# A change to a kernel

A Trainium2 kernel in Tile. Each change is traced through the code before it is run; then its result is given, and at the end why.

## The inputs

The reference program's inputs, by name, type and shape:

~~~text
x: float32 [32, 64, 512]
cond_2048: float32 [32, 512]
L0_cond_W_ih: float32 [512, 1536]
L0_cond_W_hh: float32 [512, 1536]
L0_cond_b_ih: float32 [1536]
L0_cond_b_hh: float32 [1536]
L0_attn_gamma: float32 [512]
L0_attn_Wq: float32 [512, 2048]
L0_attn_Wkv: float32 [512, 256]
L0_attn_Wo: float32 [2048, 512]
L0_cond2_coupling: float32 [512, 512]
L0_cond2_bias: float32 [512]
L0_ffn_w_gate: float32 [1408, 512]
L0_ffn_w_up: float32 [1408, 512]
L0_ffn_w_down: float32 [512, 1408]
L0_ffn_up_reorder_index: int32 [512]
L0_ffn_down_reorder_index: int32 [1408]
~~~

## The kernel

This version passes the check below. Parts that the changes do not touch are left out, as marked.

~~~python
import heapq
import itertools
from contextlib import ExitStack
import concourse.bass as bass
import concourse.tile as tile
from concourse import mybir
from concourse._compat import with_exitstack
F16 = mybir.dt.float16
F32 = mybir.dt.float32
BF16 = mybir.dt.bfloat16
I32 = mybir.dt.int32
AF = mybir.ActivationFunctionType
ALU = mybir.AluOpType
AX = mybir.AxisListType
PSUM = bass.MemoryType.PSUM
DRAM = bass.MemoryType.DRAM
P = 128
NB = 32
TB = 8
NT = NB * TB
D = 512
KC = D // P
H = 16
FF = 1408
FC = FF // P
WS = 256.0
IWS = 1.0 / WS
DT, EPS_F, ALPHA, BETA, CLAMP = 0.01, 0.08, 0.7, 0.8, 20.0
EXPO = 0x7F800000
FLOOR8 = 2.0**-6
ROUND8 = 1.5 * 2.0**20
class Plan:
    LAG = {"PE": 200.0, "V": 145.0, "S": 170.0, "G": 160.0, "SY": 0.0}
    OWN = {"PE": 0.0, "V": 130.0, "S": 145.0, "G": 105.0, "SY": 0.0}
    GROUP = 260.0
    TURNS = 8
    def __init__(self, tc):
        self.tc, self.ops, self.wr, self.rd, self.psum = tc, [], {}, {}, {}
        self.masks = {}
        self.group = None
    def region(self, ap):
        dims, size = ap.ap, ap.nbytes() // ap.size()
        key = (ap.tensor.name, ap.offset, dims, size)
        if key not in self.masks:
# ... lines 45 to 61 left out
    def touch(self, i, ap, wr, pre):
# ... lines 63 to 85 left out
        else:
            readers.setdefault(r, []).append(i)
    def add(self, eng, cost, call, out, ins, late=0.0, more=()):
        g = self.group
        if eng == "PE" and g and self.ops and self.ops[-1] is g and g["eng"] == "PE" and g["out"] == out.tensor.name \
# ... lines 91 to 104 left out
        op["pre"].discard(i)
    def place(self, pre, post, key):
        ops = self.ops
        wait = [len(p) for p in pre]
        ready, begin = [0.0] * len(ops), [0.0] * len(ops)
        soon = {e: [] for e in self.LAG}
# ... lines 111 to 116 left out
        for _ in ops:
# ... lines 118 to 131 left out
    def order(self):
# ... lines 133 to 135 left out
        for i in reversed(range(n)):
            o = ops[i]
            tail[i] += o["cost"]
            for j in o["pre"]:
                q = ops[j]
                lag = q["late"] + (self.OWN if q["eng"] == o["eng"] else self.LAG)[q["eng"]]
                pre[i].append((j, lag))
                post[j].append((i, lag))
                tail[j] = max(tail[j], tail[i] + lag)
        key, best = [-t for t in tail], None
        for _ in range(self.TURNS):
            end, begin, done = self.place(pre, post, key)
            if best is None or end < best[0]:
                best = end, begin, done
            key = [-(begin[i] + ops[i]["cost"]) for i in range(n)]
            back, begin, _ = self.place(post, pre, key)
            key = [-(begin[i] + ops[i]["cost"]) for i in range(n)]
        for o, t in zip(ops, best[1]):
            o["t"] = t
        return best[2]
    def run(self):
        with self.tc.manual_schedule():
            for i in self.order():
                for fn, a, kw in self.ops[i]["calls"]:
                    fn(*a, **kw)
class Space:
    def __init__(self, tile):
        self.base, self.pos, self.tags = tile, 0, {}
    def view(self, at, shape, dt):
        size = 2 if dt in (F16, BF16) else 4
        n = 1
        for d in shape[1:]:
            n *= d
        v = (self.base if dt == F32 else self.base.bitcast(dt))[:shape[0], at // size:at // size + n]
        names = "abcdef"[:len(shape) - 1]
        return v.rearrange(f"p ({' '.join(names)}) -> p {' '.join(names)}", **dict(zip(names, shape[1:]))), n * size
    def tile(self, shape, dt, name, tag=None, bufs=1):
        if tag is None or tag not in self.tags:
            at = []
            for _ in range(bufs):
                at.append(self.pos)
                self.pos += -(-self.view(0, shape, dt)[1] // 32) * 32
            assert self.pos <= 4 * self.base.shape[1], (name, self.pos)
            if tag is None:
                return self.view(at[0], shape, dt)[0]
            self.tags[tag] = [0, at, self.pos - at[-1]]
        t = self.tags[tag]
        t[0] += 1
        v, n = self.view(t[1][t[0] % len(t[1])], shape, dt)
        assert n <= t[2], name
        return v
class Engine:
    def __init__(self, plan, key, real):
        self.plan, self.key, self.real = plan, key, real
    def __getattr__(self, name):
        fn, key, plan = getattr(self.real, name), self.key, self.plan
        def call(out, *args, **kw):
            more = [kw["accum_out"]] if "accum_out" in kw else []
            ins = [getattr(a, "ap", a) if isinstance(a, bass.IndirectOffsetOnAxis) else a
                   for a in (*args, *(v for k, v in kw.items() if k != "accum_out"))]
            ins = [a for a in ins if isinstance(a, bass.AP)]
            n = out.size() // out.shape[0]
            late = 0.0
            if key == "PE":
                cost = max(25.0, 0.4375 * n)
                if ins[0].dtype == F32:
                    cost = max(213.0, 4 * cost)
                    cost = 4 * 0.4375 * max(n, 128)
            elif key == "V":
                n = max(n, ins[0].size() // ins[0].shape[0]) if ins else n
                sb = out.space != PSUM and all(a.space != PSUM for a in ins)
                cost = 68.0 + n * (6.5 if name == "reciprocal" else
                                   0.52 if sb and name in ("tensor_scalar", "tensor_copy", "memset") else 1.04)
                if any(a.size() == a.shape[0] for a in ins[1:]):
                    cost += 61.0
            elif key == "S":
                cost = (51.0 if ins[0].space == PSUM else 94.0) + 0.833 * n + (93.0 if len(ins) > 1 else 0.0)
            elif key == "G":
                if "dma" in name:
                    cost, late = 1040.0, 3000.0
                else:
                    cost = 148.0 + n * (2.1 if name == "tensor_tensor" else 0.94)
            else:
                cost, late = 560.0, 1600.0 + out.nbytes() / 150.0
            plan.add(key, cost, (fn, (out, *args), kw), out, ins, late, more)
        return call
@with_exitstack
def fused(ctx: ExitStack, tc: tile.TileContext, x, cond, wih, whh, bih, bhh, gamma,
# ... lines 224 to 226 left out
    V, S, G, PE, SY = (Engine(plan, k, e) for k, e in (
        ("V", nc.vector), ("S", nc.scalar), ("G", nc.gpsimd), ("PE", nc.tensor), ("SY", nc.sync)))
    NBLK = T // TB
    a_half = 0.5 * DT
    kS = a_half * IWS
    sb = ctx.enter_context(tc.tile_pool(name="sb", bufs=1))
    dram = ctx.enter_context(tc.tile_pool(name="dram", bufs=1, space=DRAM))
    psum = ctx.enter_context(tc.tile_pool(name="psum", bufs=1, space=PSUM))
    def block(name, size):
        return sb.tile([P, size // 4], F32, name=name)
    per = Space(block("per", 15 * 1024 + 128))
    keep = Space(block("keep", 28 * 1024))
    b_in, b_rec, b_att, b_mix = block("in", 32 * 1024 + 1024), block("rec", 33 * 1024 + 768), \
        block("att", 53 * 1024 + 256), block("mix", 45 * 1024 - 512)
    s_in, s_wo = Space(b_in), Space(b_in)
    s_rec, s_ffw = Space(b_rec), Space(b_rec)
    s_st, s_att = Space(b_att), Space(b_att)
    pa, pb = Space(b_mix), Space(b_mix)
    banks = [Space(psum.tile([P, 512], F32, name=f"bank{j}")) for j in range(8)]
    def psb_tile(j, shape=(P, 512), dt=F32):
        return banks[j].view(0, shape, dt)[0]
    nb, nbanks = [0], [2]
    def bank(shape=(P, 512), dt=F32):
        nb[0] += 1
        return psb_tile((6, 7, 5)[nb[0] % nbanks[0]], shape, dt)
    id32 = per.tile([P, P], F32, name="id32")
    id16 = per.tile([P, P], F16, name="id16")
    avg = per.tile([P, P], F32, name="avg")
    ones = per.tile([P, P], F32, name="ones")
    nhalf = per.tile([P, 2], F32, name="nhalf")
    cos_s = per.tile([P, T], F32, name="cos_s")
    sin_s = per.tile([P, T], F32, name="sin_s")
    mrow = per.tile([TB, P], BF16, name="mrow")
    mcol = per.tile([TB, 8, TB], BF16, name="mcol")
    gam = per.tile([P, KC], F32, name="gam")
    gam_s = per.tile([P, KC], F32, name="gam_s")
    def constants():
        SY.dma_start(id32, ident)
        S.copy(id16, id32)
        V.memset(avg, 1.0 / D)
        V.memset(ones, 1.0)
# ... lines 268 to 270 left out
        for dst, src, tag in ((mrow, rows, "mr"), (mcol.rearrange("p j t -> p (j t)"), mask, "mc")):
            st = s_st.tile([TB, P], F32, tag=tag, name=tag, bufs=1)
            sv = st[:, :src.shape[1]]
            SY.dma_start(sv, src)
            V.tensor_copy(dst, sv)
        SY.dma_start(gam, gamma)
        V.tensor_scalar(gam_s, gam, WS, None, ALU.mult)
    xn_d = [dram.tile([P, 2, KC, NT], F16, name=f"xn_d{n}") for n in range(NBLK)]
    x1_d = [dram.tile([P, KC, NT], F32, name=f"x1_d{n}") for n in range(NBLK)]
    v_d = [dram.tile([NT, 2, P], F16, name=f"v_d{n}") for n in range(NBLK)]
    wq_d = [dram.tile([P, KC, 2, P], F16, name=f"wq_d{h}") for h in range(H)]
    wgu_d = dram.tile([P, KC, 2, FF], F16, name="wgu_d")
    wdn_d = dram.tile([P, FC, D], F16, name="wdn_d")
    wo_d = [dram.tile([P, 2, D], F16, name=f"wo_d{h}") for h in range(H)]
    wsc = per.tile([P, 3, FC], F32, name="wsc")
    wsd = per.tile([P, KC], F32, name="wsd")
    umask = per.tile([P, KC], F32, name="umask")
    wkv_s = per.tile([P, KC, 2, 2 * P], F16, name="wkv_s")
    cpl = per.tile([P, KC, 2, D], F16, name="cpl")
    def split_w(dst, src, width, scale):
        for c0 in range(0, width, 1024):
            w = min(1024, width - c0)
            st = s_st.tile([P, 1024], F32, tag="wst", name="wst", bufs=6)
            SY.dma_start(st[:, :w], src[:, c0:c0 + w])
            hi, lo = dst[:, 0, c0:c0 + w], dst[:, 1, c0:c0 + w]
            S.activation(hi, st[:, :w], AF.Copy, scale=scale)
            V.scalar_tensor_tensor(lo, st[:, :w], scale, hi, ALU.mult, ALU.subtract)
    def quant(y, tmp, dst, e1, e2):
        V.tensor_scalar(tmp.bitcast(I32), y.bitcast(I32), EXPO, None, ALU.bitwise_and)
        V.tensor_scalar(tmp, tmp, FLOOR8, ROUND8, ALU.max, ALU.mult)
        e1.tensor_tensor(y, y, tmp, ALU.add)
        e2.tensor_tensor(dst, y, tmp, ALU.subtract)
    wih_s = s_in.tile([P, KC, 2, 3 * D], F16, name="wih_s")
    whh_s = s_rec.tile([P, KC, 2, 3 * D], F16, name="whh_s")
    brow = s_st.tile([1, 4, D], F32, name="brow")
    SY.dma_start(brow[:, 0:3, :], bih.rearrange("(o g d) -> o g d", o=1, g=3))
    SY.dma_start(brow[:, 3, :], bhh.rearrange("(o g d) -> o g d", o=1, g=3)[:, 2, :])
    brow2 = s_st.tile([1, 2, D], F32, name="brow2")
    SY.dma_start(brow2, bhh.rearrange("(o g d) -> o g d", o=1, g=3)[:, 0:2, :])
    V.tensor_tensor(brow[:, 0:2, :], brow[:, 0:2, :], brow2, ALU.add)
    bhl = pa.tile([2, 4, D], F16, name="bhl")
    blo = s_st.tile([1, 4, D], F16, name="blo")
# ... lines 313 to 315 left out
    one2 = s_rec.tile([2, P], F16, name="one2")
    V.memset(one2, 1.0)
    h0 = s_rec.tile([P, KC, NB], F32, name="h0")
    SY.dma_start(h0, cond.rearrange("(k p) b -> p k b", p=P))
    def load_x(n):
        xt = s_in.tile([P, KC, NT], F32, tag="xt", name="xt", bufs=1)
        SY.dma_start(xt, x[:, n * TB:(n + 1) * TB, :].rearrange("(k p) t b -> p k (t b)", p=P))
        xs = s_in.tile([P, KC, 2, NT], F16, tag="xs", name="xs", bufs=1)
        for k in range(KC):
            S.copy(xs[:, k, 0, :], xt[:, k, :])
            G.tensor_tensor(xs[:, k, 1, :], xt[:, k, :], xs[:, k, 0, :], ALU.subtract)
        return xs
    ST = 2 * NB
    def gates_in(q, xs):
        t0 = (q % 4) * ST
        pr = psb_tile(q % 2, (P, KC, 2, 2, NB))
        pz = psb_tile(2 + q % 2, (P, KC, 2, 2, NB))
        pn = psb_tile(5, (P, KC, ST))
        for g, out in ((0, lambda m: pr[:, m, :, 0, :]), (2, lambda m: pn[:, m, :]), (1, lambda m: pz[:, m, :, 0, :])):
            for m in range(KC):
                c = (g * KC + m) * P
                PE.matmul(out(m), bhl[:, g, m * P:(m + 1) * P], one2[:, :ST],
                          start=(m == 0), stop=False, skip_group_check=True)
                for k in range(KC):
                    for i, (wl, xl) in enumerate(((0, 0), (1, 0), (0, 1))):
                        PE.matmul(out(m), wih_s[:, k, wl, c:c + P], xs[:, k, xl, t0:t0 + ST],
                                  start=False, stop=(m == KC - 1 and k == KC - 1 and i == 2), skip_group_check=True)
        gn = s_rec.tile([P, KC, ST], F32, tag="gn", name="gn", bufs=2)
        S.copy(gn, pn)
        return pr, pz, gn
    def rec_mm(out, w, mbase, hh, part, start=False):
        for m in range(KC):
            c = (mbase + m) * P
            for k in range(KC):
                if part == 0:
                    PE.matmul(out(m)[:, 1, :], w[:, k, 1, c:c + P], hh[:, k, 0, :],
                              start=(start and m == 0 and k == 0), stop=False, skip_group_check=True)
                else:
                    PE.matmul(out(m), w[:, k, 0, c:c + P], hh[:, k, :, :],
                              start=False, stop=(m == KC - 1 and k == KC - 1), skip_group_check=True)
    def gru_step(gates, hprev, hh, hs, i):
        def t4(tag, bufs=1):
            return s_rec.tile([P, KC, NB], F32, tag=tag, name=tag, bufs=bufs)
# ... lines 359 to 361 left out
        def rr(m):
            return pr[:, m, j, :, :]
        def zz(m):
            return pz[:, m, j, :, :]
        def nn_(m):
            return pn[:, m, :, :]
# ... lines 368 to 376 left out
        tr = t4("g_tr")
        r = t4("g_r")
        V.tensor_reduce(r, pr[:, :, j, :, :].rearrange("p m h b -> p m b h"), AX.X, ALU.add)
        S.activation(tr, r, AF.Tanh, scale=0.5 * IWS)
# ... lines 381 to 385 left out
        S.activation(nn, hn, AF.Tanh, scale=IWS)
# ... lines 387 to 389 left out
        S.activation(tz, z, AF.Tanh, scale=0.5 * IWS)
# ... lines 391 to 394 left out
        hh2 = s_rec.tile([P, KC, 2, NB], F16, tag="hh", name="hh", bufs=2)
# ... lines 396 to 400 left out
    def norm(n, hs):
        h2 = hs.rearrange("p k t b -> p k (t b)")
        def t1(tag):
            return pa.tile([P, NT], F32, tag=tag, name=tag, bufs=1)
        s = t1("l_s")
        G.tensor_tensor(s, h2[:, 0, :], h2[:, 1, :], ALU.add)
        G.tensor_tensor(s, s, h2[:, 2, :], ALU.add)
        G.tensor_tensor(s, s, h2[:, 3, :], ALU.add)
        pm = bank((P, 2, NT))
        PE.matmul(pm[:, 0, :], avg, s, start=True, stop=True)
        xc = pa.tile([P, KC, NT], F32, tag="l_xc", name="l_xc", bufs=1)
        for k in range(KC):
            V.tensor_tensor(xc[:, k, :], h2[:, k, :], pm[:, 0, :], ALU.subtract)
        s = t1("l_s")
        S.activation(s, xc[:, 0, :], AF.Square)
        for k in range(1, KC):
            sq = t1("l_sq")
            S.activation(sq, xc[:, k, :], AF.Square)
            G.tensor_tensor(s, s, sq, ALU.add)
        pv = bank((P, 2))
        for j in range(2):
            PE.matmul(pv[:, j:j + 1], s[:, j * P:(j + 1) * P], avg[:, 0:1], start=True, stop=True)
        va = pa.tile([P, 2], F32, tag="l_v", name="l_v", bufs=1)
        V.tensor_scalar(va, pv, 1e-5, None, ALU.add)
        G.tensor_tensor(va, va, nhalf, ALU.pow)
        pb_ = bank((P, NT))
        for j in range(2):
            PE.matmul(pb_[:, j * P:(j + 1) * P], va[:, j:j + 1].broadcast_to([P, P]), id32, start=True, stop=True)
        xn = pa.tile([P, 2, KC, NT], F16, tag="xn", name="xn", bufs=1)
        for k in range(KC):
            V.tensor_tensor(xc[:, k, :], xc[:, k, :], pb_, ALU.mult)
            src = xc[:, k, :].rearrange("p (t b) -> p b t", b=NB)
            hi = xn[:, 0, k, :].rearrange("p (b t) -> p b t", b=NB)
            lo = xn[:, 1, k, :].rearrange("p (b t) -> p b t", b=NB)
            S.copy(hi, src)
            G.tensor_tensor(lo, src, hi, ALU.subtract)
        SY.dma_start(xn_d[n], xn)
    def ffn_prep(pp):
        d32 = didx.bitcast(I32)
        dix = pp.tile([P, FC, 2], I32, name="dix")
        G.dma_start(dix, d32.rearrange("(c p w) -> p c w", p=P, w=2))
        ddx = pp.tile([P, FC, 2], I32, name="ddx")
# ... lines 443 to 445 left out
        uix = pp.tile([P, KC, 2], I32, name="uix")
        G.dma_start(uix, uidx.bitcast(I32).rearrange("(c p w) -> p c w", p=P, w=2))
        uf = pp.tile([P, KC], F32, name="uf")
        V.tensor_copy(uf, uix[:, :, 0])
        io = pp.tile([P, D], F32, tag="tm", name="io", bufs=2)
        G.iota(io, [[1, D]], base=0, channel_multiplier=0, allow_small_or_imprecise_dtypes=True)
        oh = s_st.tile([P, KC, D], F16, tag="wst", name="oh")
        for c in range(KC):
            V.tensor_scalar(oh[:, c, :], io, uf[:, c:c + 1], None, ALU.is_equal)
        one16 = pp.tile([P, P], F16, name="one16")
# ... lines 456 to 459 left out
        cnt = pp.tile([P, D], F32, name="cnt")
        V.tensor_copy(cnt, pc)
        msk = pp.tile([P, D], F32, name="msk")
# ... lines 463 to 470 left out
        for c in range(FC):
            for s, w in enumerate((wg, wu)):
                wt = pp.tile([P, D], F32, tag="wt", name="wt", bufs=2)
                G.indirect_dma_start(wt, None, w, bass.IndirectOffsetOnAxis(ap=ddx[:, c, 0:1], axis=0))
                tm = pp.tile([P, D], F32, tag="tm", name="tm", bufs=2)
                G.tensor_tensor(tm, wt, msk, ALU.mult)
                am = pp.tile([P, 1], F32, tag="am", name="am", bufs=4)
                V.tensor_reduce(am, tm, AX.X, ALU.max, apply_absolute_value=True)
                V.tensor_scalar(wsc[:, s, c:c + 1], am, 1.0 / (448.0 * 448.0), None, ALU.mult)
                rc = pp.tile([P, 1], F32, tag="rc", name="rc", bufs=4)
# ... lines 481 to 484 left out
                q16 = pp.tile([P, D], F16, tag="q16", name="q16", bufs=1)
# ... lines 486 to 489 left out
                wr = pp.tile([P, KC, P], F16, tag="wr", name="wr", bufs=1)
# ... lines 491 to 493 left out
        def wd_tile(c):
            wd = pp.tile([P, D], F32, tag="wt", name="wd", bufs=2)
            G.indirect_dma_start(wd, None, wdt, bass.IndirectOffsetOnAxis(ap=dix[:, c, 0:1], axis=0))
            return wd
        mx = pp.tile([P, D], F32, tag="tm", name="mx", bufs=2)
        mn = pp.tile([P, D], F32, tag="tm", name="mn", bufs=2)
# ... lines 500 to 506 left out
        pt = bank((P, KC, P))
        for k in range(KC):
            PE.transpose(pt[:, k, :], mx[:, k * P:(k + 1) * P], id32)
        am = pp.tile([P, KC], F32, name="amd")
        V.tensor_reduce(am, pt, AX.X, ALU.max)
        V.tensor_scalar(wsd, am, 1.0 / (448.0 * 448.0), None, ALU.mult)
        rc = pp.tile([P, KC], F32, name="rcd")
        V.reciprocal(rc, am)
        V.tensor_scalar(rc, rc, 448.0, None, ALU.mult)
        dg = pp.tile([P, KC, P], F32, tag="wt", name="dgd", bufs=2)
# ... lines 517 to 523 left out
        for c in range(FC):
            y = wd_tile(c)
            G.tensor_tensor(y, y, rcb, ALU.mult)
            tm = pp.tile([P, D], F32, tag="tm", name="tm", bufs=2)
            q16 = pp.tile([P, D], F16, tag="q16", name="q16", bufs=1)
            quant(y, tm, q16, G, G)
            SY.dma_start(wdn_d[:, c, :], q16)
            yield
        V.tensor_tensor(wsc[:, 1, :], wsc[:, 1, :], wsc[:, 0, :], ALU.mult)
        V.tensor_scalar(wsc[:, 2, :], wsc[:, 0, :], 0.5, None, ALU.mult)
        V.tensor_scalar(wsc[:, 1, :], wsc[:, 1, :], 0.5, None, ALU.mult)
    kk = keep.tile([P, 2, NB, T], F16, name="kk")
    vv = keep.tile([P, NB, 2, P], F16, name="vv")
    at2 = [keep.tile([P, 8, 2, 64], F16, name=f"at{j}") for j in range(2)]
    for a in (kk, vv, *at2):
        G.memset(a, 0.0)
    qo = s_att.tile([P, NB, 2, P], F16, name="qo")
    wo_s = s_wo.tile([P, H, 2, D], F16, name="wo_s")
    def bc_t(tab, n, m):
        return tab[:, n * TB:(n + 1) * TB].unsqueeze(1).broadcast_to([P, m, TB])
    def mm3(ps, wT, xn):
        for k in range(KC):
            for q, (wl, xl) in enumerate(((0, 0), (0, 1), (1, 0))):
                PE.matmul(ps, wT(k, wl), xn[:, xl, k, :],
                          start=(k == 0 and q == 0), stop=(k == KC - 1 and q == 2))
    def rotate(n, ps, m, hi, lo):
        r = m * NB
        p3 = ps.rearrange("p (r t) -> p r t", t=TB)
        sw = s_att.tile([P, 2 * NB, TB], F32, tag="sw", name="sw", bufs=2)[:, 0:r]
        S.copy(sw[0:64], p3[64:128])
        S.copy(sw[64:128], p3[0:64])
        t1 = s_att.tile([P, 2 * NB, TB], F32, tag="t1", name="t1", bufs=2)[:, 0:r]
        V.tensor_tensor(t1, p3, bc_t(cos_s, n, r), ALU.mult)
        G.tensor_tensor(sw, sw, bc_t(sin_s, n, r), ALU.mult)
        G.tensor_tensor(t1, t1, sw, ALU.add)
        t4 = t1.rearrange("p (m b) t -> p m b t", m=m)
        S.copy(hi, t4)
        V.tensor_tensor(lo, t4, hi, ALU.subtract)
    def attn_head(n):
        j0, jn = n * TB, (n + 1) * TB
        xn = s_att.tile([P, 2, KC, NT], F16, tag="xnb", name="xnb", bufs=1)
        SY.dma_start(xn, xn_d[n])
        pk = bank((P, NT))
        mm3(pk, lambda k, l: wkv_s[:, k, l, 0:P], xn)
        rotate(n, pk, 1, *(kk[:, l:l + 1, :, j0:jn] for l in range(2)))
        for g in range(2):
            pv = bank((P, P))
            for k in range(KC):
                for q, (xl, wl) in enumerate(((0, 0), (0, 1), (1, 0))):
                    PE.matmul(pv, xn[:, xl, k, g * P:(g + 1) * P], wkv_s[:, k, wl, P:2 * P],
                              start=(k == 0 and q == 0), stop=(k == KC - 1 and q == 2))
            vt = s_att.tile([P, 2, P], F16, tag="vt", name="vt", bufs=2)
            S.activation(vt[:, 0, :], pv, AF.Copy, scale=IWS)
            V.scalar_tensor_tensor(vt[:, 1, :], pv, IWS, vt[:, 0, :], ALU.mult, ALU.subtract)
            SY.dma_start(v_d[n][g * P:(g + 1) * P], vt)
        for dup in (0, 64):
            SY.dma_start(vv[dup + j0:dup + jn], v_d[n].rearrange("(b t) l d -> t b l d", t=TB))
        yield
        for h2 in range(H // 2):
            ps = bank((P, 2, NT))
            for j in range(2):
                wqh = s_att.tile([P, KC, 2, P], F16, tag="wqh", name="wqh", bufs=4)
                SY.dma_start(wqh, wq_d[2 * h2 + j])
                mm3(ps[:, j, :], lambda k, l: wqh[:, k, l, :], xn)
            rotate(n, ps.rearrange("p m t -> p (m t)"), 2,
                   *(qo[:, :, l, 2 * h2 * TB:2 * (h2 + 1) * TB].rearrange("p b (m t) -> p m b t", m=2)
                     for l in range(2)))
            yield
        for g in range(4):
            at = at2[g % 2]
            ps = bank((P, 8, 64))
            PE.matmul(ps[:, :, j0:jn], mrow, mcol, start=True, stop=False, skip_group_check=True)
            for j in range(8):
                b = g * 8 + j
                for q, (ql, kl) in enumerate(((0, 0), (0, 1), (1, 0))):
                    PE.matmul(ps[:, j, 0:jn], qo[:, b, ql, :], kk[:, kl, b, 0:jn],
                              start=False, stop=(j == 7 and q == 2), skip_group_check=True)
            s = s_att.tile([P, 8, 64], F32, tag="sm", name="sm", bufs=2)
            sv = s[:, :, 0:jn]
            mx = s_att.tile([P, 8], F32, tag="mx", name="mx", bufs=2)
            V.tensor_reduce(mx, ps[:, :, 0:jn], AX.X, ALU.max)
            V.tensor_scalar(mx, mx, -P ** -0.5, None, ALU.mult)
            sm = s_att.tile([P, 8], F32, tag="ss", name="ss", bufs=2)
            for j in range(8):
                S.activation(sv[:, j], ps[:, j, 0:jn], AF.Exp, bias=mx[:, j:j + 1], scale=P ** -0.5,
                             accum_out=sm[:, j:j + 1])
            V.reciprocal(sm, sm)
            G.tensor_tensor(sv, sv, sm.unsqueeze(2).broadcast_to([P, 8, jn]), ALU.mult)
            S.copy(at[:, :, 0, 0:jn], sv)
            V.tensor_tensor(at[:, :, 1, 0:jn], sv, at[:, :, 0, 0:jn], ALU.subtract)
            pt = bank((P, 8, P), F16)
            for j in range(8):
                PE.transpose(pt[:, j, :], at[:, j, :, :].rearrange("p l c -> p (l c)"), id16)
            aT = s_att.tile([P, 8, P], F16, tag="aT", name="aT", bufs=2)
            S.copy(aT, pt)
            for j4 in range(2):
                po = bank((P, 4, P))
                for j in range(4):
                    b = g * 8 + j4 * 4 + j
                    for l in range(2):
                        PE.matmul(po[:, j, :], vv[:, b, l, :], aT[:, j4 * 4 + j, :], start=(l == 0), stop=(l == 1))
                b0 = g * 8 + j4 * 4
                S.copy(qo[:, b0:b0 + 4, 0, :], po)
                V.tensor_tensor(qo[:, b0:b0 + 4, 1, :], po, qo[:, b0:b0 + 4, 0, :], ALU.subtract)
            yield
    def attn_out(n):
        j0, jn = n * TB, (n + 1) * TB
        x1 = s_att.tile([P, KC, TB, NB], F32, tag="x1", name="x1", bufs=2)
        SY.dma_start(x1, x[:, j0:jn, :].rearrange("(k p) t b -> p k t b", p=P))
        for hf in range(2):
            po = psb_tile(1 + hf, (P, KC, 4, NB))
            t0 = 4 * hf
            for h in range(H):
                for m in range(KC):
                    for q, (wl, ol) in enumerate(((0, 0), (0, 1), (1, 0))):
                        PE.matmul(po[:, m], wo_s[:, h, wl, m * P:(m + 1) * P],
                                  qo[:, :, ol, h * TB + t0:h * TB + t0 + 4].rearrange("p b t -> p t b"), start=(h == 0 and m == 0 and q == 0),
                                  stop=(h == H - 1 and m == KC - 1 and q == 2), skip_group_check=True)
            xh = x1[:, :, t0:t0 + 4, :]
            V.scalar_tensor_tensor(xh, po, IWS, xh, ALU.mult, ALU.add)
            SY.dma_start(x1_d[n][:, :, t0 * NB:(t0 + 4) * NB], xh.rearrange("p m t b -> p m (t b)"))
            for m in range(KC):
                S.activation(xh[:, m], xh[:, m], AF.Identity, bias=bsc[:, m:m + 1], scale=a_half)
        return x1
    xs = load_x(0)
    for k in range(KC):
        split_w(wih_s[:, k], wih[k * P:(k + 1) * P, :], 3 * D, WS)
# ... lines 651 to 655 left out
    hh = s_rec.tile([P, KC, 2, NB], F16, tag="hh", name="hh", bufs=2)
    V.tensor_copy(hh[:, :, 0, :], h0)
    V.tensor_tensor(hh[:, :, 1, :], h0, hh[:, :, 0, :], ALU.subtract)
    for k in range(KC):
        split_w(wkv_s[:, k], wkv[k * P:(k + 1) * P, :], 2 * P, gam_s[:, k:k + 1])
        split_w(cpl[:, k], coup[k * P:(k + 1) * P, :], D, WS)
    bsc = per.tile([P, KC], F32, name="bsc")
    SY.dma_start(bsc, fbias)
    V.tensor_scalar(bsc, bsc, -ALPHA / BETA, a_half, ALU.add, ALU.mult)
    first = attn_head(0)
    def wq_prep():
        for k in range(KC):
            for g in range(H // 4):
                st = s_st.tile([P, 4, P], F32, tag="wst", name="wst")
                SY.dma_start(st, wq[k * P:(k + 1) * P, g * 512:(g + 1) * 512].rearrange("p (h c) -> p h c", h=4))
                sp = s_st.tile([P, 4, 2, P], F16, tag="wsp", name="wsp", bufs=2)
                S.activation(sp[:, :, 0, :], st, AF.Copy, scale=gam_s[:, k:k + 1])
                V.scalar_tensor_tensor(sp[:, :, 1, :], st, gam_s[:, k:k + 1], sp[:, :, 0, :], ALU.mult, ALU.subtract)
                for h in range(4):
                    SY.dma_start(wq_d[4 * g + h][:, k], sp[:, h])
            yield
    def wo_prep():
        for h in range(H):
            st = pa.tile([P, D], F32, tag="wt", name="st")
            SY.dma_start(st, wo[h * P:(h + 1) * P, :])
            sp = pa.tile([P, 2, D], F16, tag="tm", name="sp")
            S.activation(sp[:, 0, :], st, AF.Copy, scale=WS)
            V.scalar_tensor_tensor(sp[:, 1, :], st, WS, sp[:, 0, :], ALU.mult, ALU.subtract)
            SY.dma_start(wo_d[h], sp)
            if h % 2:
                yield
    bulk = itertools.chain(wq_prep(), ffn_prep(pa), wo_prep())
    for n in range(NBLK):
        hs = pa.tile([P, KC, TB, NB], F32, tag="hs", name="hs", bufs=2)
        for i in range(TB):
            hprev, hh = gru_step(gates[i // 2 % 2], hprev, hh, hs, i)
            if i % 2 == 1:
                q = 4 * n + i // 2 + 2
                if q % 4 == 0 and q // 4 < NBLK:
                    xs = load_x(q // 4)
                if q // 4 < NBLK:
                    gates[q % 2] = gates_in(q, xs)
            if n > 0 and i % 2 == 0:
                next(first, None)
        norm(n, hs)
        for _ in range(4 if n < NBLK - 1 else 100):
            next(bulk, None)
    nbanks[0] = 3
    for _ in first:
        pass
    for h in range(0, H):
        SY.dma_start(wo_s[:, h], wo_d[h])
    wgu = s_ffw.tile([P, KC, 2, FF], F16, name="wgu")
    wdn = s_ffw.tile([P, FC, D], F16, name="wdn")
    q1 = pb.tile([P, KC, NB], F32, name="q0")
    SY.dma_start(q1, cond.rearrange("(k p) b -> p k b", p=P))
    pi = pb.tile([P, KC, NB], F32, tag="f_pi", name="pi0", bufs=2)
    V.tensor_scalar(pi, q1, -ALPHA / BETA, a_half, ALU.add, ALU.mult)
    PLO, PHI = a_half * (-CLAMP - ALPHA / BETA), a_half * (CLAMP - ALPHA / BETA)
    A_, c_ = a_half * a_half * EPS_F, a_half * EPS_F * BETA
# ... lines 716 to 723 left out
    def fhn_step(q1, pi, drv, dst):
        def t4(tag, bufs=1):
            return pb.tile([P, KC, NB], F32, tag=tag, name=tag, bufs=bufs)
        def stt(out, a, k, b, op1=ALU.add):
            V.scalar_tensor_tensor(out, a, k, b, ALU.mult, op1)
        def couple(q):
            tt = pb.tile([P, KC, 2, NB], F16, tag="f_tt", name="f_tt", bufs=2)
            S.activation(tt[:, :, 0, :], q, AF.Tanh)
            th = t4("f_th")
            S.activation(th, q, AF.Tanh)
            V.tensor_tensor(tt[:, :, 1, :], th, tt[:, :, 0, :], ALU.subtract)
            nev[0] += 1
            ps = psb_tile(0, (P, KC, 2, NB))
            rec_mm(lambda m: ps[:, m, :, :], cpl, 0, tt, 0, start=True)
            rec_mm(lambda m: ps[:, m, :, :], cpl, 0, tt, 1)
            return ps
        def local(q, f):
            s, v = t4("f_s"), t4("f_v")
            S.activation(s, q, AF.Square, scale=(f / 3.0) ** 0.5)
            V.scalar_tensor_tensor(v, s, -f, q, ALU.add, ALU.mult)
            return v
        def finish(ps, base, k, tag):
            q = t4(tag)
            stt(q, ps[:, :, 1, :], k, base)
            stt(q, ps[:, :, 0, :], k, q)
            return q
        w, r1, r2, r3, m, f, g = (t4(x) for x in ("f_w", "f_r1", "f_r2", "f_r3", "f_m", "f_f", "f_g"))
        u1, u2 = t4("f_u"), t4("f_u2")
        ps = couple(q1)
# ... lines 753 to 757 left out
        S.activation(u1, pi, AF.Copy, scale=c_)
# ... lines 759 to 765 left out
        S.activation(u2, pi, AF.Copy, scale=g0_)
        stt(g, q1, g1_, u2)
        q2 = finish(ps, b, kS, "f_q2")
        ps = couple(q2)
        v = local(q2, a_half)
        b = t4("f_b")
        G.tensor_tensor(b, r2, v, ALU.subtract)
        stt(r3, q2, -2.0 * A_, r3)
        stt(f, q2, 1.0 + 2.0 * c_ * A_, f)
        stt(g, q2, g2_, g)
        q3 = finish(ps, b, kS, "f_q3")
        ps = couple(q3)
        v = local(q3, 2.0 * a_half)
        b = t4("f_b")
        G.tensor_tensor(b, r3, v, ALU.subtract)
        stt(f, q3, 2.0 - 2.0 * A_, f)
        stt(g, q3, g3_, g)
        q4 = finish(ps, b, 2.0 * kS, "f_q4")
        ps = couple(q4)
        v = local(q4, a_half / 3.0)
        b = t4("f_b")
        G.tensor_tensor(f, f, q4, ALU.add)
        stt(b, f, 1.0 / 3.0, v, ALU.subtract)
        qn = finish(ps, b, kS / 3.0, "f_q2")
        V.tensor_scalar(dst, qn, CLAMP, -CLAMP, ALU.min, ALU.max)
        pn = t4("f_pi", 2)
        stt(g, q4, g4_, g)
        V.tensor_scalar(pn, g, PHI, PLO, ALU.min, ALU.max)
        return dst, pn
    FT = 4 * NB
    def row_max(src, tag):
        m1 = pb.tile([P, FT], F32, tag="m1", name="m1", bufs=1)
        V.tensor_reduce(m1, src.rearrange("p c t -> p t c"), AX.X, ALU.max, apply_absolute_value=True)
        pt = fbank((P, P))
        PE.transpose(pt, m1, id32)
        am = pb.tile([P, 2], F32, tag="am", name="am", bufs=2)
        V.tensor_reduce(am[:, 0:1], pt, AX.X, ALU.max)
        V.reciprocal(am[:, 1:2], am[:, 0:1])
        V.tensor_scalar(am[:, 1:2], am[:, 1:2], 448.0, None, ALU.mult)
        pb_ = fbank((P, 2, FT))
        for j in range(2):
            PE.matmul(pb_[:, j, :], am[:, j:j + 1].broadcast_to([P, P]), id32, start=True, stop=True)
        ab = pb.tile([P, 2, FT], F32, tag=f"ab{tag}", name="ab", bufs=1)
        S.copy(ab, pb_)
        return ab[:, 0, :], ab[:, 1, :]
    nf = [0]
    def fbank(shape):
        nf[0] += 1
        return psb_tile(3 + nf[0] % 2, shape)
    def ffn_tile(i, qt):
        n, o = i // 2, (i % 2) * FT
        key = n + 1 + 0.5 * (i % 2)
        x1 = pb.tile([P, KC, FT], F32, tag="x1c", name="x1c", bufs=1)
        SY.dma_start(x1, x1_d[n][:, :, o:o + FT])
        qm = pb.tile([P, KC, FT], F32, tag="tmq", name="qm", bufs=1)
        for k in range(KC):
            S.activation(qm[:, k, :], qt[:, k, :], AF.Copy, scale=umask[:, k:k + 1])
        ab, rc = row_max(qm, "x")
        qx = pb.tile([P, KC, FT], F16, tag="qx", name="qx", bufs=1)
        y = pb.tile([P, KC, FT], F32, tag="qy", name="qy", bufs=1)
        G.tensor_tensor(y, qt, rc.unsqueeze(1).broadcast_to([P, KC, FT]), ALU.mult)
        tm = pb.tile([P, KC, FT], F32, tag="tmq", name="tmq", bufs=1)
        quant(y, tm, qx, V, G)
        tt = pb.tile([P, FC, FT], F32, tag="tt", name="tt", bufs=1)
        for c0 in range(0, FC, 2):
            nc_ = min(2, FC - c0)
            ps = fbank((P, 2, 2, FT))
            for c in range(c0, c0 + nc_):
                for s in range(2):
                    for k in range(KC):
                        PE.matmul(ps[:, c - c0, s, :], wgu[:, k, s, c * P:(c + 1) * P], qx[:, k, :],
                                  start=(k == 0), stop=(k == KC - 1))
            g = pb.tile([P, 2, FT], F32, tag="g", name="g", bufs=2)
            V.tensor_tensor(g[:, 0:nc_], ps[:, 0:nc_, 0, :], ab.unsqueeze(1).broadcast_to([P, nc_, FT]), ALU.mult)
            th = pb.tile([P, 2, FT], F32, tag="th", name="th", bufs=1)
            for c in range(c0, c0 + nc_):
                S.activation(th[:, c - c0], g[:, c - c0], AF.Tanh, scale=wsc[:, 2, c:c + 1])
            V.scalar_tensor_tensor(g[:, 0:nc_], th[:, 0:nc_], 1.0, g[:, 0:nc_], ALU.add, ALU.mult)
            u = pb.tile([P, 2, FT], F32, tag="u", name="u", bufs=2)
            for c in range(c0, c0 + nc_):
                S.activation(u[:, c - c0], ps[:, c - c0, 1, :], AF.Copy, scale=wsc[:, 1, c:c + 1])
            G.tensor_tensor(tt[:, c0:c0 + nc_], u[:, 0:nc_], g[:, 0:nc_], ALU.mult)
        at_, rc = row_max(tt, "t")
        G.tensor_tensor(at_, at_, ab, ALU.mult)
        tq = pb.tile([P, FC, FT], F16, tag="tq", name="tq", bufs=1)
        for c0 in range(0, FC, 4):
            c1 = min(FC, c0 + 4)
            y = tt[:, c0:c1, :]
            V.tensor_tensor(y, y, rc.unsqueeze(1).broadcast_to([P, c1 - c0, FT]), ALU.mult)
            tm = pb.tile([P, KC, FT], F32, tag="tmq", name="tmq", bufs=1)
            quant(y, tm[:, 0:c1 - c0, :], tq[:, c0:c1, :], V, G)
        ps = fbank((P, KC, FT))
        for m in range(KC):
            for c in range(FC):
                PE.matmul(ps[:, m, :], wdn[:, c, m * P:(m + 1) * P], tq[:, c, :], start=(c == 0), stop=(c == FC - 1))
            y = pb.tile([P, FT], F32, tag="yo", name="yo", bufs=2)
            V.scalar_tensor_tensor(y, ps[:, m, :], wsd[:, m:m + 1], at_, ALU.mult, ALU.mult)
            G.tensor_tensor(x1[:, m, :], y, x1[:, m, :], ALU.add)
        SY.dma_start(out[:, i * FT:(i + 1) * FT].rearrange("(k p) t -> p k t", p=P), x1)
    dr = attn_out(0)
    SY.dma_start(wgu, wgu_d)
    SY.dma_start(wdn, wdn_d)
    done = []
    for n in range(NBLK):
        cur, trc = dr, []
        for i in range(TB):
            if i % 4 == 0:
                trc.append(pb.tile([P, KC, 4, NB], F32, tag="trc", name="trc", bufs=4))
            q1, pi = fhn_step(q1, pi, cur[:, :, i, :], trc[-1][:, :, i % 4, :])
        if n + 1 < NBLK:
            for _ in attn_head(n + 1):
                pass
            dr = attn_out(n + 1)
        for j, tr in enumerate(done):
            ffn_tile(2 * (n - 1) + j, tr.rearrange("p k t b -> p k (t b)"))
        done = trc
    for j, tr in enumerate(done):
        ffn_tile(2 * (NBLK - 1) + j, tr.rearrange("p k t b -> p k (t b)"))
    plan.run()
_NAMES = ["x", "cond_2048", "L0_cond_W_ih", "L0_cond_W_hh", "L0_cond_b_ih", "L0_cond_b_hh", "L0_attn_gamma",
          "L0_attn_Wq", "L0_attn_Wkv", "L0_attn_Wo", "L0_cond2_coupling", "L0_cond2_bias", "L0_ffn_w_gate",
          "L0_ffn_w_up", "L0_ffn_w_down", "L0_ffn_up_reorder_index", "L0_ffn_down_reorder_index"]
def layouts(inputs, T=64):
# ... lines 889 to 901 left out
    ang = (np.arange(T, dtype=f)[None, :] * freq[:, None]).astype(f)
    a["cos"] = (np.concatenate([np.cos(ang), np.cos(ang)]) * f(IWS)).astype(f)
    a["sin"] = (np.concatenate([-np.sin(ang), np.sin(ang)]) * f(IWS)).astype(f)
    row, col = np.arange(TB)[:, None], np.arange(64)[None, :] % TB
    a["rows"] = (np.arange(P)[None, :] % TB == row).astype(f)
    a["mask"] = np.where(col > row, f(-3e38), f(0)).astype(f)
    a["ident"] = np.eye(P, dtype=f)
    return a
def program(arrays, T=64):
    import concourse.bacc as bacc
    nc = bacc.Bacc("TRN2", target_bir_lowering=False, num_devices=1)
    named, args = {}, []
    for name, v in arrays.items():
        named[f"in_{name}_dram"] = v
        args.append(nc.dram_tensor(f"in_{name}_dram", v.shape, mybir.dt.from_np(v.dtype), kind="ExternalInput").ap())
    args.append(nc.dram_tensor("out_0_dram", (D, T * NB), F32, kind="ExternalOutput").ap())
    with tile.TileContext(nc, schedule_with_timeline_sim=True) as tc:
        fused(tc, *args, T=T)
    return nc, named
def kernel(**inputs):
    import numpy as np
    from concourse.bass_utils import run_bass_kernel_spmd
    nc, named = program(layouts(inputs))
    r = run_bass_kernel_spmd(nc, [named], core_ids=[0])
    got = r.results[0]["out_0_dram"]
    return np.ascontiguousarray(got.reshape(D, 64, NB).transpose(2, 1, 0))
~~~

## The check

Each version is built for the chip and then run in the instruction-level simulator with its race detector on. The run must end, and the outputs must be finite and agree with the reference within bounds. A version can fail by a data race, a semaphore race, a deadlock, NaN or inf, wrong values, a read of memory that it has not written, or a refusal by the build. The simulator fills memory that was never written with NaN and refuses most reads of bytes that still belong to an earlier tile. Tile gives a tile its slot at its first write; tiles of one tag take their slots in the order in which the code first writes them, while other ready work may be reordered; a deadlock over slots is found when the kernel is built.

## Change 1, to the kernel above

~~~diff
--- before.py
+++ after.py
@@ -169,6 +169,8 @@
         v = (self.base if dt == F32 else self.base.bitcast(dt))[:shape[0], at // size:at // size + n]
         names = "abcdef"[:len(shape) - 1]
         return v.rearrange(f"p ({' '.join(names)}) -> p {' '.join(names)}", **dict(zip(names, shape[1:]))), n * size
+    def over(self, tag, shape, dt):
+        return self.view(self.tags[tag][1][0], shape, dt)[0]
     def tile(self, shape, dt, name, tag=None, bufs=1):
         if tag is None or tag not in self.tags:
             at = []
@@ -234,10 +236,10 @@
     psum = ctx.enter_context(tc.tile_pool(name="psum", bufs=1, space=PSUM))
     def block(name, size):
         return sb.tile([P, size // 4], F32, name=name)
-    per = Space(block("per", 15 * 1024 + 128))
+    per = Space(block("per", 15 * 1024))
     keep = Space(block("keep", 28 * 1024))
-    b_in, b_rec, b_att, b_mix = block("in", 32 * 1024 + 1024), block("rec", 33 * 1024 + 768), \
-        block("att", 53 * 1024 + 256), block("mix", 45 * 1024 - 512)
+    b_in, b_rec, b_att, b_mix = block("in", 32 * 1024), block("rec", 33 * 1024), \
+        block("att", 58 * 1024 + 256), block("mix", 41 * 1024 + 512)
     s_in, s_wo = Space(b_in), Space(b_in)
     s_rec, s_ffw = Space(b_rec), Space(b_rec)
     s_st, s_att = Space(b_att), Space(b_att)
@@ -245,10 +247,11 @@
     banks = [Space(psum.tile([P, 512], F32, name=f"bank{j}")) for j in range(8)]
     def psb_tile(j, shape=(P, 512), dt=F32):
         return banks[j].view(0, shape, dt)[0]
-    nb, nbanks = [0], [2]
     def bank(shape=(P, 512), dt=F32):
-        nb[0] += 1
-        return psb_tile((6, 7, 5)[nb[0] % nbanks[0]], shape, dt)
+        return psb_tile(6, shape, dt)
+    ring, turn = [7], itertools.count()
+    def abank(shape, dt=F32):
+        return psb_tile(ring[next(turn) % len(ring)], shape, dt)
     id32 = per.tile([P, P], F32, name="id32")
     id16 = per.tile([P, P], F16, name="id16")
     avg = per.tile([P, P], F32, name="avg")
@@ -559,15 +562,17 @@
         t4 = t1.rearrange("p (m b) t -> p m b t", m=m)
         S.copy(hi, t4)
         V.tensor_tensor(lo, t4, hi, ALU.subtract)
-    def attn_head(n):
+    drive = []
+    FT = 4 * NB
+    def attention(n):
         j0, jn = n * TB, (n + 1) * TB
         xn = s_att.tile([P, 2, KC, NT], F16, tag="xnb", name="xnb", bufs=1)
         SY.dma_start(xn, xn_d[n])
-        pk = bank((P, NT))
+        pk = abank((P, NT))
         mm3(pk, lambda k, l: wkv_s[:, k, l, 0:P], xn)
         rotate(n, pk, 1, *(kk[:, l:l + 1, :, j0:jn] for l in range(2)))
         for g in range(2):
-            pv = bank((P, P))
+            pv = abank((P, P))
             for k in range(KC):
                 for q, (xl, wl) in enumerate(((0, 0), (0, 1), (1, 0))):
                     PE.matmul(pv, xn[:, xl, k, g * P:(g + 1) * P], wkv_s[:, k, wl, P:2 * P],
@@ -580,18 +585,19 @@
             SY.dma_start(vv[dup + j0:dup + jn], v_d[n].rearrange("(b t) l d -> t b l d", t=TB))
         yield
         for h2 in range(H // 2):
-            ps = bank((P, 2, NT))
+            ps = abank((P, 2, NT))
             for j in range(2):
-                wqh = s_att.tile([P, KC, 2, P], F16, tag="wqh", name="wqh", bufs=4)
+                wqh = s_att.tile([P, KC, 2, P], F16, tag="wqh", name="wqh", bufs=3)
                 SY.dma_start(wqh, wq_d[2 * h2 + j])
                 mm3(ps[:, j, :], lambda k, l: wqh[:, k, l, :], xn)
             rotate(n, ps.rearrange("p m t -> p (m t)"), 2,
                    *(qo[:, :, l, 2 * h2 * TB:2 * (h2 + 1) * TB].rearrange("p b (m t) -> p m b t", m=2)
                      for l in range(2)))
             yield
-        for g in range(4):
+        def values(g):
             at = at2[g % 2]
-            ps = bank((P, 8, 64))
+            ao = s_att.tile([P, 8, 2, P], F16, tag="ao", name="ao", bufs=2)
+            ps = abank((P, 8, 64))
             PE.matmul(ps[:, :, j0:jn], mrow, mcol, start=True, stop=False, skip_group_check=True)
             for j in range(8):
                 b = g * 8 + j
@@ -611,40 +617,48 @@
             G.tensor_tensor(sv, sv, sm.unsqueeze(2).broadcast_to([P, 8, jn]), ALU.mult)
             S.copy(at[:, :, 0, 0:jn], sv)
             V.tensor_tensor(at[:, :, 1, 0:jn], sv, at[:, :, 0, 0:jn], ALU.subtract)
-            pt = bank((P, 8, P), F16)
+            pt = abank((P, 8, P), F16)
             for j in range(8):
                 PE.transpose(pt[:, j, :], at[:, j, :, :].rearrange("p l c -> p (l c)"), id16)
-            aT = s_att.tile([P, 8, P], F16, tag="aT", name="aT", bufs=2)
-            S.copy(aT, pt)
             for j4 in range(2):
-                po = bank((P, 4, P))
+                aT = s_att.tile([P, 4, P], F16, tag="aT", name="aT", bufs=3)
+                S.copy(aT, pt[:, j4 * 4:j4 * 4 + 4, :])
+                po = abank((P, 4, P))
                 for j in range(4):
                     b = g * 8 + j4 * 4 + j
                     for l in range(2):
-                        PE.matmul(po[:, j, :], vv[:, b, l, :], aT[:, j4 * 4 + j, :], start=(l == 0), stop=(l == 1))
-                b0 = g * 8 + j4 * 4
-                S.copy(qo[:, b0:b0 + 4, 0, :], po)
-                V.tensor_tensor(qo[:, b0:b0 + 4, 1, :], po, qo[:, b0:b0 + 4, 0, :], ALU.subtract)
-            yield
-    def attn_out(n):
-        j0, jn = n * TB, (n + 1) * TB
-        x1 = s_att.tile([P, KC, TB, NB], F32, tag="x1", name="x1", bufs=2)
-        SY.dma_start(x1, x[:, j0:jn, :].rearrange("(k p) t b -> p k t b", p=P))
-        for hf in range(2):
-            po = psb_tile(1 + hf, (P, KC, 4, NB))
-            t0 = 4 * hf
+                        PE.matmul(po[:, j, :], vv[:, b, l, :], aT[:, j, :], start=(l == 0), stop=(l == 1))
+                b0 = j4 * 4
+                S.copy(ao[:, b0:b0 + 4, 0, :], po)
+                V.tensor_tensor(ao[:, b0:b0 + 4, 1, :], po, ao[:, b0:b0 + 4, 0, :], ALU.subtract)
+            return ao
+        def project(g, ao):
+            po = psb_tile(1 + g % 2, (P, KC, TB, 8))
             for h in range(H):
                 for m in range(KC):
                     for q, (wl, ol) in enumerate(((0, 0), (0, 1), (1, 0))):
                         PE.matmul(po[:, m], wo_s[:, h, wl, m * P:(m + 1) * P],
-                                  qo[:, :, ol, h * TB + t0:h * TB + t0 + 4].rearrange("p b t -> p t b"), start=(h == 0 and m == 0 and q == 0),
+                                  ao[:, :, ol, h * TB:(h + 1) * TB].rearrange("p b t -> p t b"),
+                                  start=(h == 0 and m == 0 and q == 0),
                                   stop=(h == H - 1 and m == KC - 1 and q == 2), skip_group_check=True)
-            xh = x1[:, :, t0:t0 + 4, :]
-            V.scalar_tensor_tensor(xh, po, IWS, xh, ALU.mult, ALU.add)
-            SY.dma_start(x1_d[n][:, :, t0 * NB:(t0 + 4) * NB], xh.rearrange("p m t b -> p m (t b)"))
+            xg = x1.rearrange("p k t b -> p (k t) b")[:, :, g * 8:(g + 1) * 8]
+            V.scalar_tensor_tensor(xg, po.rearrange("p k t b -> p (k t) b"), IWS, xg, ALU.mult, ALU.add)
+        aos = [values(0)]
+        yield
+        aos.append(values(1))
+        yield
+        x1 = s_att.tile([P, KC, TB, NB], F32, tag="x1", name="x1", bufs=2)
+        SY.dma_start(x1, x[:, j0:jn, :].rearrange("(k p) t b -> p k t b", p=P))
+        for g in range(4):
+            project(g, aos[g])
+            if g < 2:
+                aos.append(values(g + 2))
+        for hf in range(2):
+            xh = x1[:, :, 4 * hf:4 * hf + 4, :].rearrange("p m t b -> p m (t b)")
+            SY.dma_start(x1_d[n][:, :, hf * FT:(hf + 1) * FT], xh)
             for m in range(KC):
                 S.activation(xh[:, m], xh[:, m], AF.Identity, bias=bsc[:, m:m + 1], scale=a_half)
-        return x1
+        drive.append(x1)
     xs = load_x(0)
     for k in range(KC):
         split_w(wih_s[:, k], wih[k * P:(k + 1) * P, :], 3 * D, WS)
@@ -662,7 +676,7 @@
     bsc = per.tile([P, KC], F32, name="bsc")
     SY.dma_start(bsc, fbias)
     V.tensor_scalar(bsc, bsc, -ALPHA / BETA, a_half, ALU.add, ALU.mult)
-    first = attn_head(0)
+    first = attention(0)
     def wq_prep():
         for k in range(KC):
             for g in range(H // 4):
@@ -685,6 +699,7 @@
             if h % 2:
                 yield
     bulk = itertools.chain(wq_prep(), ffn_prep(pa), wo_prep())
+    npre = 0
     for n in range(NBLK):
         hs = pa.tile([P, KC, TB, NB], F32, tag="hs", name="hs", bufs=2)
         for i in range(TB):
@@ -695,16 +710,17 @@
                     xs = load_x(q // 4)
                 if q // 4 < NBLK:
                     gates[q % 2] = gates_in(q, xs)
-            if n > 0 and i % 2 == 0:
+            if n > 0 and i % 2 == 0 and npre < 11:
+                npre += 1
                 next(first, None)
         norm(n, hs)
         for _ in range(4 if n < NBLK - 1 else 100):
             next(bulk, None)
-    nbanks[0] = 3
+    ring += [6, 5]
+    for h in range(0, H):
+        SY.dma_start(wo_s[:, h], wo_d[h])
     for _ in first:
         pass
-    for h in range(0, H):
-        SY.dma_start(wo_s[:, h], wo_d[h])
     wgu = s_ffw.tile([P, KC, 2, FF], F16, name="wgu")
     wdn = s_ffw.tile([P, FC, D], F16, name="wdn")
     q1 = pb.tile([P, KC, NB], F32, name="q0")
@@ -792,7 +808,6 @@
         stt(g, q4, g4_, g)
         V.tensor_scalar(pn, g, PHI, PLO, ALU.min, ALU.max)
         return dst, pn
-    FT = 4 * NB
     def row_max(src, tag):
         m1 = pb.tile([P, FT], F32, tag="m1", name="m1", bufs=1)
         V.tensor_reduce(m1, src.rearrange("p c t -> p t c"), AX.X, ALU.max, apply_absolute_value=True)
@@ -805,7 +820,7 @@
         pb_ = fbank((P, 2, FT))
         for j in range(2):
             PE.matmul(pb_[:, j, :], am[:, j:j + 1].broadcast_to([P, P]), id32, start=True, stop=True)
-        ab = pb.tile([P, 2, FT], F32, tag=f"ab{tag}", name="ab", bufs=1)
+        ab = pb.tile([P, 2, FT], F32, tag=f"ab{tag}", name="ab", bufs=2 if tag == "x" else 1)
         S.copy(ab, pb_)
         return ab[:, 0, :], ab[:, 1, :]
     nf = [0]
@@ -814,18 +829,16 @@
         return psb_tile(3 + nf[0] % 2, shape)
     def ffn_tile(i, qt):
         n, o = i // 2, (i % 2) * FT
-        key = n + 1 + 0.5 * (i % 2)
-        x1 = pb.tile([P, KC, FT], F32, tag="x1c", name="x1c", bufs=1)
-        SY.dma_start(x1, x1_d[n][:, :, o:o + FT])
-        qm = pb.tile([P, KC, FT], F32, tag="tmq", name="qm", bufs=1)
+        qm = pb.tile([P, KC, FT], F32, tag="tmx", name="qm", bufs=1)
         for k in range(KC):
             S.activation(qm[:, k, :], qt[:, k, :], AF.Copy, scale=umask[:, k:k + 1])
         ab, rc = row_max(qm, "x")
         qx = pb.tile([P, KC, FT], F16, tag="qx", name="qx", bufs=1)
         y = pb.tile([P, KC, FT], F32, tag="qy", name="qy", bufs=1)
         G.tensor_tensor(y, qt, rc.unsqueeze(1).broadcast_to([P, KC, FT]), ALU.mult)
-        tm = pb.tile([P, KC, FT], F32, tag="tmq", name="tmq", bufs=1)
+        tm = pb.tile([P, KC, FT], F32, tag="tmx", name="tmx", bufs=1)
         quant(y, tm, qx, V, G)
+        yield
         tt = pb.tile([P, FC, FT], F32, tag="tt", name="tt", bufs=1)
         for c0 in range(0, FC, 2):
             nc_ = min(2, FC - c0)
@@ -845,6 +858,7 @@
             for c in range(c0, c0 + nc_):
                 S.activation(u[:, c - c0], ps[:, c - c0, 1, :], AF.Copy, scale=wsc[:, 1, c:c + 1])
             G.tensor_tensor(tt[:, c0:c0 + nc_], u[:, 0:nc_], g[:, 0:nc_], ALU.mult)
+        yield
         at_, rc = row_max(tt, "t")
         G.tensor_tensor(at_, at_, ab, ALU.mult)
         tq = pb.tile([P, FC, FT], F16, tag="tq", name="tq", bufs=1)
@@ -852,8 +866,10 @@
             c1 = min(FC, c0 + 4)
             y = tt[:, c0:c1, :]
             V.tensor_tensor(y, y, rc.unsqueeze(1).broadcast_to([P, c1 - c0, FT]), ALU.mult)
-            tm = pb.tile([P, KC, FT], F32, tag="tmq", name="tmq", bufs=1)
+            tm = pb.over("u", [P, KC, FT], F32)
             quant(y, tm[:, 0:c1 - c0, :], tq[:, c0:c1, :], V, G)
+        x1 = pb.over("g", [P, KC, FT], F32)
+        SY.dma_start(x1, x1_d[n][:, :, o:o + FT])
         ps = fbank((P, KC, FT))
         for m in range(KC):
             for c in range(FC):
@@ -862,25 +878,35 @@
             V.scalar_tensor_tensor(y, ps[:, m, :], wsd[:, m:m + 1], at_, ALU.mult, ALU.mult)
             G.tensor_tensor(x1[:, m, :], y, x1[:, m, :], ALU.add)
         SY.dma_start(out[:, i * FT:(i + 1) * FT].rearrange("(k p) t -> p k t", p=P), x1)
-    dr = attn_out(0)
+    behind = []
+    def feed(i, tr):
+        tile_ = ffn_tile(i, tr.rearrange("p k t b -> p k (t b)"))
+        next(tile_)
+        for old in behind:
+            for _ in old:
+                pass
+        next(tile_)
+        behind[:] = [tile_]
     SY.dma_start(wgu, wgu_d)
     SY.dma_start(wdn, wdn_d)
     done = []
     for n in range(NBLK):
-        cur, trc = dr, []
+        cur, trc = drive[n], []
         for i in range(TB):
             if i % 4 == 0:
                 trc.append(pb.tile([P, KC, 4, NB], F32, tag="trc", name="trc", bufs=4))
             q1, pi = fhn_step(q1, pi, cur[:, :, i, :], trc[-1][:, :, i % 4, :])
         if n + 1 < NBLK:
-            for _ in attn_head(n + 1):
+            for _ in attention(n + 1):
                 pass
-            dr = attn_out(n + 1)
         for j, tr in enumerate(done):
-            ffn_tile(2 * (n - 1) + j, tr.rearrange("p k t b -> p k (t b)"))
+            feed(2 * (n - 1) + j, tr)
         done = trc
     for j, tr in enumerate(done):
-        ffn_tile(2 * (NBLK - 1) + j, tr.rearrange("p k t b -> p k (t b)"))
+        feed(2 * (NBLK - 1) + j, tr)
+    for tile_ in behind:
+        for _ in tile_:
+            pass
     plan.run()
 _NAMES = ["x", "cond_2048", "L0_cond_W_ih", "L0_cond_W_hh", "L0_cond_b_ih", "L0_cond_b_hh", "L0_attn_gamma",
           "L0_attn_Wq", "L0_attn_Wkv", "L0_attn_Wo", "L0_cond2_coupling", "L0_cond2_bias", "L0_ffn_w_gate",
~~~

### Trace

1. The diff, hunk by hunk.
   - `Space.over`: returns a view at a tag's first slot.
   - Blocks resized: per 15360, in 32768, rec 33792, att 59648, mix 42496 bytes.
   - `bank` becomes bank 6 only. `abank` walks `ring`, which is `[7]` at first.
   - `attn_head` and `attn_out` become `attention(n)`: `wqh` on 3 slots, new tag `ao` (2 slots), `aT` halved in size on 3 slots, `values(g)`, `project(g, ao)` on banks 1 and 2, result appended to `drive`.
   - Main loop: `npre < 11` caps the early steps. `ring += [6, 5]` comes after the loop, and the `wo_s` loads move before the drain of `first`.
   - `ffn_tile` becomes a three-stage generator: `abx` gets 2 slots, `tmq` becomes `tmx`, and `over("u")` and `over("g")` serve as scratch. `feed` and `behind` drive it.

2. SBUF total. Before: 15488+28672+33792+34560+54528+45568 = 212608. After: 15360+28672+32768+33792+59648+42496 = 212736. The Trainium skill's SBUF page gives about 208 KiB usable per partition on trn2, so this just fits, with hardly any bytes left.

3. Do the blocks hold their tiles?
   - in: `wih_s` 24576 + `xt` 4096 + `xs` 4096 = 32768, exact; `wo_s` is 16·2·512·2 = 32768, exact.
   - `s_ffw`: 22528 + 11264 = 33792, exact.
   - per: 512+256+512+512+32+256+256+256+128+32+32+160+32+32+4096+8192+32 = 15328 of 15360.
   - `s_att`: qo 16384, xnb 4096, sw 4096, t1 4096, vt 1024, wqh 6144, ao 8192, sm 4096, mx 64, ss 64, aT 3072, x1 8192 = 59520 of 59648.
   - `pb`: q0 512, f_pi 1024, f_tt 1024, sixteen visible 512-byte step tiles 8192, trc 8192, m1 512, am 64, abx 2048, abt 1024, tmx 2048, qx 1024, qy 2048, tt 5632, g 2048, th 1024, u 2048, tq 2816, yo 1024 = 42304 of 42496.
   - `pa`: about 37.7 KB is visible, and some lines of `ffn_prep` are left out. `s_rec`'s step tiles in `gru_step` are partly left out too. Neither sum can be completed, and nothing printed exceeds its block.

4. The early steps of `attention(0)`. It yields once after K/V, eight times over `h2`, then after `values(0)` and after `values(1)`: 11 yields. Calls happen at even `i` for n > 0. n=1 gives K/V and h2 0 to 2; n=2 gives h2 3 to 6; n=3 gives h2=7 at i=0, `values(0)` at i=2, `values(1)` at i=4. Then `npre` is 11 and calling stops, so `project` is not reached before `wo_s` is loaded. `wq_d` is filled by the four bulk steps after `norm(0)`, ahead of h2=0. NBLK is 8, so all of this falls inside the loop, before `ring += [6, 5]`.

5. Is one bank enough for attention while `ring` is `[7]`? `ring[next(turn) % len(ring)]` is `ring[0]` for every draw, so bank 7 each time. K/V: `pk` is consumed by `rotate` before `pv` is written; each `pv` is consumed by `vt` before the next; each `h2` `ps` is consumed by its `rotate`. Those hold in code order.

6. Inside `values(0)` there are three kinds of draw. `ps` (scores) is last read by the `Exp` activations, before `pt`. Then `pt = abank((P, 8, P), F16)` fills bank 7: 8·128·2 = 2048 bytes. The loop follows:
   - j4=0: `S.copy(aT, pt[:, j4 * 4:j4 * 4 + 4, :])` reads bytes 0 to 1023. `po = abank((P, 4, P))` is bank 7 again, 4·128·4 = 2048 bytes, the whole bank. The eight matmuls write it, and `ao[:, 0:4]` is taken from it.
   - j4=1: `S.copy(aT, pt[:, 4:8, :])` reads bytes 1024 to 2047 of bank 7. Those bytes now hold `po[:, 2:4, :]` in FP32 from j4=0.

   Does anything keep the second half of `pt`? The earlier code ran `S.copy(aT, pt)` over all eight before any `po`. The new code copies half, and the FP32 output destroys the other half. With `ring = [7, 6, 5]` the next two draws after `pt` are different banks, so the damage is confined to `values(0)` and `values(1)` of block 0.

7. Could this surface as a race instead? Both views come from `banks[7]`, one base tile, and calls are recorded in code order. The bodies of `touch` and `region` are partly left out, but overlapping views of one tile are what the kernel relies on throughout. The visible code order is read of half 0, matmul writes, then read of half 1. Even with every dependency kept, the last read returns `po`'s bytes. The bytes were written, so it is not an unwritten read either.

8. What values result? Each FP32 word of `po` is read as two F16 numbers. The upper half gives an ordinary F16 for moderate values. The lower half is the low 16 mantissa bits of an FP32 sum of products, effectively arbitrary. An F16 exponent of all ones comes up in about 1 of 32 of them. Per partition 256 such halves are read over 128 partitions, so about a thousand inf or NaN land in `aT`.

9. Do they reach the output? `po` for j4=1 contracts `vv[:, b, l, :]` with `aT` over 128 partitions. Rows of `vv` past block 0's keys were set by `G.memset(a, 0.0)` or hold later data, and 0 times inf or NaN is NaN, so zero rows do not mask it. NaN enters `ao[:, 4:8]`, `project(0)` and `project(1)` add it into `x1`, and that goes to `x1_d[0]`. `ffn_tile` adds `x1_d` as a residual before `out`, so a clamp in `fhn_step` cannot hide it.

10. `bank()` on bank 6 alone: in `norm`, `pm` is read by all four subtracts before `pv`'s matmuls, and `pv` by `va` before `pb_`. In the printed part of `ffn_prep`, `pc` goes to `cnt` and `pt` to `am`. Its other draws are left out.

11. `ao` on two slots: the order is values 0, 1, project 0, values 2, project 1, values 3, project 2, 3, so each slot is read before reuse. `project`'s `po` is 256 FP32 columns in bank 1 or 2. Only h=0, m=0, q=0 has `start`, which clears the bank's bits, and the other `m` ranges then overwrite first, as the skill's PSUM page describes. The operand `[P, 8, 8]` gives 64 columns, matching `po[:, m]`.

12. The FFN pipeline: `feed` runs stage 1 of the new tile, stage 3 of the old, then stage 2 of the new. `tt`, `u` and `g` are rewritten only after the old stage 3 has used them. `abx` needs two slots and has two. The two 1024-byte slots of `g`, and of `u`, are adjacent, so the 2048-byte `over` views fit. `qt` is read in stage 1 only, and `behind` is drained at the end.

13. Weighing. The space sums that step 3 could complete, `ao`, the bank 1 and 2 groups and the FFN stages close on the printed lines. The fault in step 6 occurs on every schedule, twice over, with no ordering violated. By step 8 its product is non-finite rather than merely wrong, and by step 9 it survives to the output. The forecast is NaN or inf, first in `aT` or `ao` of block 0, with finite wrong values as the lesser alternative.

Verdict before the run: it produces NaN or inf (chance of passing: 3 in 100).

### Result

The version produced NaN or inf.

~~~text
NonfiniteError: bank7_76 has 1028 nan elements, 1.568603515625%
~~~

## Trying a fix

Step 6 found this fault. `bank7_76` is bank 7; 1028 at 1.5686% means 65536 elements, which are the 128 by 512 F16 values of `pt[:, 4:8, :]`, near step 8's thousand. A repair can copy both halves before the first `po`; the three `aT` slots allow that.

~~~diff
--- before.py
+++ after.py
@@ -621,7 +621,11 @@
             for j in range(8):
                 PE.transpose(pt[:, j, :], at[:, j, :, :].rearrange("p l c -> p (l c)"), id16)
+            aTs = []
             for j4 in range(2):
                 aT = s_att.tile([P, 4, P], F16, tag="aT", name="aT", bufs=3)
                 S.copy(aT, pt[:, j4 * 4:j4 * 4 + 4, :])
+                aTs.append(aT)
+            for j4 in range(2):
+                aT = aTs[j4]
                 po = abank((P, 4, P))
                 for j in range(4):
~~~

Both copies now read `pt` before any `po` writes bank 7, so no FP32 word is read as F16. Two `aT` tiles are live at once and the tag has three slots, so no space is added and the next group's draws come after these matmuls. Every other printed draw is consumed before the next one. What remains is a second fault hidden so far, most likely in left-out draws of `bank` or in the FFN scratch; the printed lines show none. Chance of passing: 83 in 100.

The patched version passed the check.

The run confirms that making both copies before the first `po` cures the fault; the patched version was not run on a chip. With one bank, that `po` gives up starting before the second copy. The try's "are the 128 by 512 F16 values" says more than the message, which names no type: `po` read as FP32 has 65536 elements too. Non-finite `aT` entries, however, sit in the even columns, where the low halves fall, and each spoils its column in all 128 partitions. That would make nearly half of `po` non-finite, far more than 1028 elements.

## Why change 1 failed

Bytes of a bank that are still to be read must be read before code order overwrites them. The rule comes from the code: `abank` returns bank 7 on every draw while `ring` is `[7]`. Before the change, `S.copy(aT, pt)` emptied all of `pt` before either `po`. A chip would be harmed as well, because the program itself orders the overwrite before the read.

The trace in hindsight. Step 6 decided it, and step 8's estimate holds. Step 13, "first in `aT` or `ao` of block 0", is not borne out: the message names bank 7, and its count fits the operand of the second copy. Step 9, "or hold later data", is false here: `values(0)` and `values(1)` of block 0 precede `attention(1)` in code order, so `vv` outside block 0's rows still holds the memset's zero. The result settles step 7's doubt about race against value. Step 3 left `pa` and `s_rec` open because of left-out lines, and step 10 did the same for some draws; the patched version passed with all of them unchanged. The spread of NaN to the output was not run.

To carry over. When one whole-tile copy out of a PSUM bank is split into parts, check whether the bank picker can return the same bank between the parts, using the ring length in force at that point of the build.
